# A change to a kernel

A Trainium2 kernel in raw Bass. Each change is traced through the code before it is run; then its result is given, and at the end why.

## The inputs

From the reference program:

~~~python
kernel_name = 'mk_xattn_ffn_d1_seqx_r2_6e580a'
~~~

The reference program's inputs, by name, type and shape:

~~~text
x: float32 [4, 2048, 512]
ctx_1024: float32 [4, 154, 512]
L0_xattn_Wq: float32 [512, 512]
L0_xattn_bq: float32 [512]
L0_xattn_Wk: float32 [512, 512]
L0_xattn_bk: float32 [512]
L0_xattn_Wv: float32 [512, 512]
L0_xattn_bv: float32 [512]
L0_xattn_Wo: float32 [512, 512]
L0_xattn_bo: float32 [512]
L0_ffn_w1: float32 [2048, 512]
L0_ffn_conv_w: float32 [2048, 1, 3]
L0_ffn_conv_b: float32 [2048]
L0_ffn_w2: float32 [512, 2048]
~~~

## The kernel

This version passes the check below. Parts that the changes do not touch are left out, as marked.

~~~python
from contextlib import ExitStack
import concourse.bass as bass
from concourse import mybir
ALU = mybir.AluOpType
ACT = mybir.ActivationFunctionType
AX = mybir.AxisListType
F32 = mybir.dt.float32
F16 = mybir.dt.float16
F8 = mybir.dt.float8e4
P = 128
HALF = 1536.0
ROUND = 1.5 * 2.0 ** 23
WS = 256.0
# ... lines 14 to 17 left out
def build(nc, x, ctx_in, Wq, bq, Wk, bk, Wv, bv, Wo, bo, w1, conv_w, conv_b, w2, out):
    NBATCH, L, D = x.shape
    S = ctx_in.shape[1]
    CH = w1.shape[0]
    HD = 32
    NG = D // P
    J = P // HD
    H = NG * J
    KT = D // P
    CT = CH // P
    TB = 512
    TT = TB // P
    BPB = L // TB
    NB = NBATCH * BPB
# ... lines 32 to 35 left out
    PAIR = 2 * S
# ... lines 37 to 39 left out
    xf = x.rearrange("b l d -> (b l) d")
    of = out.rearrange("b l d -> (b l) d")
# ... lines 42 to 44 left out
    fx_d = nc.dram_tensor("fx_scratch", (3 * NB + 1, D), F32).ap()
    def at(t, per, k):
        return t * per + k
    with ExitStack() as ctx:
        def sb(name, shape, dt):
            return ctx.enter_context(nc.sbuf_tensor(name, shape, dt))
        def sem(name):
            return ctx.enter_context(nc.semaphore(name))
# ... lines 53 to 68 left out
        csum2 = sb("csum2", [1, D], F16)
# ... lines 70 to 72 left out
        kB = sb("kB", [P, NG, J * S], F16)
# ... lines 74 to 83 stand in the diff
        xqT = sb("xqT", [P, KT, TB], F16)
        srow = sb("srow", [P, TB], F32)
        h = sb("h", [P, CT // 2, TB, 2], F32)
        GW = TB + 2
# ... lines 88 to 96 left out
        st1 = sb("st1", [P, TT, 6], F32)
        mv1 = sb("mv1", [P, TT, 2], F32)
        nw1 = sb("nw1", [P, 4, TT], F32)
        nb1 = sb("nb1", [P, TT], F32)
        st2 = sb("st2", [P, TT, 6], F32)
        mv2 = sb("mv2", [P, TT, 2], F32)
# ... lines 103 to 109 stand in the diff
        negm = sb("negm", [P, TT, H], F16)
        negmT = sb("negmT", [H, TB], F16)
        ps = ctx.enter_context(nc.psum_tensor("ps", [P, 8, 512], F32))
        A = [ps[:, i, :] for i in range(6)]
        F = [ps[:, 6 + i, :] for i in range(2)]
        TURN = [A[0], A[1], A[4], A[5]]
        OT = [A[5], A[4], F[0], F[1]]
        OB = [A[4], A[5], F[0], F[1]]
# ... lines 118 to 131 left out
        fhq = xnf[:, 896:1024].bitcast(F16)[:, 0:CT * NF].rearrange("p (c t) -> p c t", c=CT)
# ... lines 133 to 135 left out
        fmv = xnf[0:N3, 1160:1162]
# ... lines 137 to 142 stand in the diff
            if s == NB:
                return A[4 + i % 2]
# ... lines 145 to 150 stand in the diff
            bank = A[4] if k < 2 else A[5] if s == NB - 1 else F[0]
            return bank.bitcast(F16)[:, (k % 2) * TB:(k % 2 + 1) * TB]
        def row_bank(s):
            return F[0] if s == NB - 1 else A[2]
# ... lines 155 to 158 left out
        def hlq(i):
            return osb[:, i, :].bitcast(F16)[:, 0:2 * D:2]
# ... lines 161 to 188 left out
        su_tp = sem("su_tp")
# ... lines 190 to 206 left out
        w_bias = sem("w_bias")
        csum_ok = sem("csum_ok")
        kb_in = sem("kb_in")
        kv_in = sem("kv_in")
        x_in = sem("x_in")
        ln1 = sem("ln1")
        pw1 = sem("pw1")
        xn_ok = sem("xn_ok")
        xt_ok = sem("xt_ok")
        xth = sem("xth")
        xtl = sem("xtl")
        q_ok = sem("q_ok")
        qh_ok = sem("qh_ok")
        ql_ok = sem("ql_ok")
        q_in = sem("q_in")
        sq_ok = sem("sq_ok")
        mx_ok = sem("mx_ok")
        mt_ok = sem("mt_ok")
        mtc = sem("mtc")
        m_in = sem("m_in")
# ... lines 227 to 232 left out
        ah_ok = sem("ah_ok")
# ... lines 234 to 239 stand in the diff
        dgs_ok = sem("dgs_ok")
# ... lines 241 to 244 left out
        fx_out = [sem("fx_out_even"), sem("fx_out_odd")]
# ... lines 246 to 263 left out
        r2c = sem("r2c")
# ... lines 265 to 268 left out
        out_ok = sem("out_ok")
        stored = sem("stored")
# ... lines 271 to 286 left out
        TAP = Share((0, 1, 2, 3, 4, 5, 6, 8, 9, 10, 11, 12, 13, 14, 15), last=(0, 2, 3, 5, 6, 8, 9, 11, 12, 14))
        SCALE = Share(tuple(range(CT)), last_but_one=(0, 1, 3, 4, 6, 7, 9, 10, 12, 14), last=(1, 4, 7, 10, 12, 14))
        EARLY = 4
# ... lines 290 to 295 stand in the diff
            a = 3 * KT + 3 * (u // 2) + 2 * (u % 2)
# ... lines 297 to 305 left out
        def _(sp):
# ... lines 307 to 310 left out
            for i, W in enumerate((Wk, Wq, Wv, Wo)):
# ... lines 312 to 316 left out
            sp.wait_ge(bias_ok, 3)
# ... lines 318 to 328 stand in the diff
                sp.dma_start(w1nat[:, c], w1.rearrange("(c p) k -> p c k", p=P)[:, c]).then_inc(w_in[k], 16)
# ... lines 330 to 333 left out
            def store_v(b):
                if b < 0:
                    for bb in range(NBATCH):
                        sp.dma_start(v_d[bb * S + P:(bb + 1) * S, :], vsb[bb * HD:bb * HD + S1, V_AT[0], :]).then_inc(v_out[0], 16)
                else:
                    sp.dma_start(v_d[b * S:b * S + P, :], vsb[:, V_AT[b + 1], :]).then_inc(v_out[1], 16)
            def fetch_kb(b):
                for j in range(J):
                    sp.dma_start(kB[j * HD:(j + 1) * HD, :, j * S:(j + 1) * S],
                                 kh_d[j * HD:(j + 1) * HD, :, bass.ds(b * S, S)]).then_inc(kb_in, 16)
            def fetch_k(b):
                for j in range(J):
                    for part, src_d in enumerate((kh_d, kh_d, kl_d)):
                        sp.dma_start(kst[part * HD:(part + 1) * HD, j:H:J, 0:S],
                                     src_d[j * HD:(j + 1) * HD, :, bass.ds(b * S, S)]).then_inc(kv_in, 16)
            def fetch_v(b):
                sp.dma_start(va[:, :, 0:HD], v_d[bass.ds(b * S, P), :].rearrange("s (h d) -> s h d", h=H)).then_inc(kv_in, 16)
                for j in range(J):
                    sp.dma_start(vt[j * HD:j * HD + S1, :, j * HV:j * HV + HD],
                                 v_d[bass.ds(b * S + P, S1), :].rearrange("s (g j d) -> s g j d", g=NG, j=J)[:, :, j, :]
                                 ).then_inc(kv_in, 16)
            def slot(s, m, batch_of):
                do_q, do_a, do_f, do_m = stages(s)
# ... lines 357 to 370 stand in the diff
                    store_v(-1)
# ... lines 372 to 374 left out
                elif do_q:
                    if s >= 3:
# ... lines 377 to 384 stand in the diff
                        sp.wait_ge(pv_ok, at(s, NS, NS))
# ... lines 386 to 393 left out
                if do_q:
# ... lines 395 to 398 left out
                    for j in range(J):
                        for part, which in enumerate((0, 1, 0)):
                            sp.dma_start(qs[part * HD:(part + 1) * HD, j:H:J, :],
                                         qhl[j * HD:(j + 1) * HD, which, :, :]).then_inc(q_in, 16)
                if s == -1:
                    sp.wait_ge(su_kvh, 2 * NG + 3)
# ... lines 405 to 418 stand in the diff
                    for b in (2, 3):
                        sp.wait_ge(su_kvh, 2 * NG + 2 + b)
                        store_v(b)
                if s == NB:
                    for q in fx_out:
                        sp.wait_ge(q, 16 * NB)
                    sp.wait_ge(xqt_ok, KT * NB)
                    for bb in range(NBATCH):
                        sp.dma_start(fxr[9 * bb:9 * bb + 9, :], fx_d[12 * bb:12 * bb + 9, :]).then_inc(fx_in, 16)
                        sp.dma_start(fx2[3 * bb:3 * bb + 3, :], fx_d[12 * bb:12 * bb + 9, :].rearrange("(m r) d -> m r d", r=3)[:, 1, :]
                                     ).then_inc(fx_in, 16)
                if s == NB + 1:
                    sp.wait_ge(stored, 64 * (NB - 1))
                    sp.wait_ge(fx_dve, 26)
                    for bb in range(NBATCH):
                        sp.dma_start(of.rearrange("(n t) d -> n t d", t=TB)[4 * bb:4 * bb + 3, TB - 1, :],
                                     fx2[3 * bb:3 * bb + 3, :]).then_inc(stored, 16)
# ... lines 436 to 442 stand in the diff
            sp.wait_ge(stored, 64 * (NB - 1) + 16 * NBATCH + 16 * TT)
        @block.gpsimd
        def _(pool):
# ... lines 446 to 482 left out
            for j in range(J):
                gp.memset(vt[j * HD:j * HD + S1, :, j * HV + HD:(j + 1) * HV], 1.0).then_inc(const_ok, 1)
                one_by_one()
            gp.memset(kst[3 * HD:3 * HD + 1, :, 0:S], 1.0).then_inc(const_ok, 1)
            one_by_one()
# ... lines 488 to 494 stand in the diff
                        pool.wait_ge(fx_dve, 3)
                        gp.tensor_tensor(fnw[:, 1:2], fnw[:, 0:1], mhalf[0:N3, 0:1], ALU.pow).then_inc(fx_pw, 1)
                    if do_f and c in TAP.pool(s):
                        pool.wait_ge(c1_ok, at(s, CT, c + 1 - CT))
                        right = g[:, c % 4, 2:TB + 2]
                        gp.tensor_tensor(right, right, cw[:, c, 2:3].to_broadcast([P, TB]), ALU.mult).then_inc(c2m_ok, 1)
                        pool.wait_ge(c2m_ok, TAP.done(s, c))
                        gp.tensor_tensor(hc(c), hc(c), right, ALU.add).then_inc(c2p_ok, 1)
                def scaled(tiles):
# ... lines 504 to 512 stand in the diff
            slots(slot)
        @block.tensor
        def _(pe):
            mm, tp = nc.tensor.matmul, nc.tensor.transpose
            pe.wait_ge(const_ok, 1)
            for _ in range(WARM):
                mm(F[0], onesh[:, 0:P], onesh[:], start=True, stop=True)
# ... lines 520 to 551 left out
            for u in range(2 * NG):
# ... lines 553 to 562 left out
                cols = slice(half * PAIR, (half + 1) * PAIR)
# ... lines 564 to 580 left out
            def v_main(b, ns=range(len(V_TERMS) + 1)):
                bank = A[4 + (b == 2)]
# ... lines 583 to 593 left out
            def w1_turn(c):
# ... lines 595 to 599 left out
                bank = halves(F[c % 2], 512)
# ... lines 601 to 609 left out
            def w2_turn(c):
# ... lines 611 to 616 left out
                bank = halves(A[4 + c % 2], 512)
# ... lines 618 to 627 left out
            def slot(s, m, batch_of):
                do_q, do_a, do_f, do_m = stages(s)
# ... lines 630 to 633 left out
                def score(i):
                    gi, j = divmod(i, J + 1)
                    bank = A[i % 2]
                    if i < 2:
# ... lines 638 to 644 stand in the diff
                        pe.wait_ge(e_ok, at(s, NS, i - 1))
                    first = m == 0
                    if j < J:
                        hh = gi * J + j
                        r = mm(bank, kst[:, hh, 0:P], qs[0:3 * HD + 1, hh, :], start=True, stop=True)
                        if first:
                            r = mm(bank[:, 0:S], identh[:], maskk[:], start=False, stop=True, skip_group_check=True)
# ... lines 652 to 750 left out
                def project_out(i, k):
                    if i == 0 and k != 1:
                        pe.wait_ge(al_ok, at(s, NG, max(k + 1, 2)))
                    bank = OB[i]
                    for a, part in ((0, ah), (0, al), (1, ah)):
                        mm(bank, part(k)[:, i * P:(i + 1) * P], WoT[:, a, k, :], start=k == 0 and a == 0 and part is ah, stop=False)
                    if k == KT - 1:
                        mm(bank, onesh[0:2, 0:P], brow[:], start=False, stop=True).then_inc(op_ok, 1)
                def query_scores(i, k):
# ... lines 760 to 766 left out
                    if n >= 2:
                        pe.wait_ge(mx_ok, at(s, 16, 16 + n - 1))
                    masked = mq == 0 and i < 2
                    for half in range(2):
                        bank = A[2 * (n % 2) + half][:, 0:PAIR]
                        r = mm(bank, qhl[:, 0, k, i * P:(i + 1) * P], kB[:, k, half * PAIR:(half + 1) * PAIR],
                               start=True, stop=not masked)
# ... lines 774 to 791 stand in the diff
                        r.then_inc(xqt_ok, 1)
                def spread_row():
                    pe.wait_ge(dgs_ok, at(s, 1, 1))
                    if s == NB - 1:
                        pe.wait_ge(r2c, at(s, 1, 0))
                    for i in range(TT):
                        r = mm(row_bank(s)[:, i * P:(i + 1) * P], qm1[:, 0, i:i + 1].to_broadcast([P, P]), identf[:], start=True, stop=True)
# ... lines 799 to 811 left out
                def mm2(i, cs=range(CT)):
                    bank = ybank(s, i)
                    if cs[0] == 0:
                        if i == 0:
                            pe.wait_ge(hq_ok, at(s, CT, -CT))
                        if do_a and s != NB - 1:
                            if i < 3:
                                pe.wait_ge(x2_ok, at(s, TT, (1, 2, 4)[i]))
                            else:
                                pe.wait_ge(out_ok, at(s, 4, 2 - 8))
                        elif s == NB and i >= 2:
                            pe.wait_ge(out_ok, at(s, 4, i - 1 - 8))
                        mm(bank, negh[0:1, :], csum2[:], start=True, stop=False)
                    for c in cs:
                        r = mm(bank, hq(c)[:, i * P:(i + 1) * P], w2T[:, c, :], start=False, stop=c == CT - 1)
                    if cs[-1] == CT - 1:
                        r.then_inc(y_ok, 1)
# ... lines 829 to 896 left out
                for n in range(0 if s == NB - 1 else TT * NG):
                    if do_q:
# ... lines 899 to 902 left out
                        w2_colsum(n)
# ... lines 904 to 913 stand in the diff
                        mm(ybank(s, i), negh[0:1, :], csum2[:], start=True, stop=False)
# ... lines 915 to 919 left out
                                r.then_inc(y_ok, 1)
# ... lines 921 to 927 stand in the diff
                    spread_row()
# ... lines 929 to 932 left out
        def _(act):
            def copy(o, i, **kw):
                return nc.scalar.activation(o, i, ACT.Copy, **kw)
            n = 0
            for k in range(KT):
                for half in range(2):
                    act.wait_ge(su_tp, n + 1)
                    copy(ctxT[:, 0, k, half * PAIR:(half + 1) * PAIR], TURN[n % 4][:, 0:PAIR]).then_inc(su_hi, 1)
                    n += 1
            def weight_high(n):
                w, k = divmod(n - 2 * KT, KT)
                WT, ws = ((WkT, WS), (WqT, QS), (WvT, WS), (WoT, WS))[w]
                act.wait_ge(su_tp, n + 1)
                copy(WT[:, 0, k, :], TURN[n % 4][:, :], scale=ws).then_inc(su_hi, 1)
# ... lines 947 to 957 left out
            def v_copy(b):
                bank = A[5] if b in (-1, 2) else A[4]
# ... lines 960 to 988 left out
            def slot(s, m, batch_of):
                do_q, do_a, do_f, do_m = stages(s)
# ... lines 991 to 995 left out
                def neighbours(c):
                    first = G0 + (c % 4) * GW
                    last = first + TB
# ... lines 999 to 1005 left out
                def tap0(c):
# ... lines 1007 to 1010 left out
                    nc.scalar.activation(hc(c), g[:, c % 4, 0:TB], ACT.Identity, bias=cb[:, c:c + 1],
                                         scale=cw[:, c, 0:1]).then_inc(c0_ok, 1)
# ... lines 1013 to 1018 left out
                def srow_copy():
                    act.wait_ge(sr_ok, at(s, 1, 1))
                    copy(srow[:], row_bank(s)).then_inc(src, 1)
                def rounded(c):
# ... lines 1023 to 1027 left out
                    copy(hq(c), hc(c), bias=HALF).then_inc(hq_ok, 1)
                def rounded_late(c):
                    act.wait_ge(u_ok if c in SCALE.pool(s - 1) else v_ok, SCALE.done(s - 1, c))
                    copy(hq(c), hc(c), bias=HALF).then_inc(hq_ok, 1)
                def normalise1(first):
                    if first == 0:
                        act.wait_ge(ln1, at(s, 7, 14))
                    if first:
                        pass
                    elif do_a:
                        act.wait_ge(xt_ok, at(s, KT, KT))
# ... lines 1039 to 1058 stand in the diff
                if s == -1:
                    for u in range(2 * NG):
# ... lines 1061 to 1068 left out
                for c in range(CT + 1):
                    if s == NB and c == 8:
                        act.wait_ge(fx_dve, 12)
                        nc.scalar.activation(fxq, fxr, ACT.Copy, bias=HALF, scale=fq[:, 3:4]).then_inc(fx_act, 1)
                    if s == NB and c == 11:
                        act.wait_ge(fx_pe, 2)
                        copy(fxT.rearrange("p k t -> p (k t)"), halves(A[0], KT * N3)).then_inc(fx_act, 1)
                        copy(fsr, A[1][:, 0:N3]).then_inc(fx_act, 1)
# ... lines 1077 to 1085 left out
                    if do_m and s != NB + 1:
                        for k in range(EARLY + 2 * c, min(EARLY + 2 * c + 2, CT)):
                            rounded_late(k)
# ... lines 1089 to 1096 stand in the diff
                    if do_f and do_a and c > LASTU:
                        for k in SILUS[c - LASTU - 1]:
                            silu(k)
                    if do_f and not do_a and c >= 4:
                        silu(c - 4)
                if do_f:
# ... lines 1103 to 1117 left out
                if s == NB:
                    act.wait_ge(fx_dve, 25)
                    copy(fhq, fh, bias=HALF).then_inc(fx_act, 1)
                if do_q:
                    for k in range(NG):
                        q_high(k)
                if s == -1:
# ... lines 1125 to 1133 stand in the diff
                if do_f:
                    r2_copy()
                if s == 1:
# ... lines 1137 to 1145 stand in the diff
                        rounded(c)
# ... lines 1147 to 1161 stand in the diff
                if do_a:
# ... lines 1163 to 1168 left out
        def _(dve):
# ... lines 1170 to 1172 left out
            ve.tensor_scalar(osb[0:1, 0:3, :], osb[0:1, 0:3, :], WS, None, ALU.mult).then_inc(bias_ok, 1)
# ... lines 1174 to 1178 left out
            ve.tensor_tensor(bl[:, 1:3], osb[0:1, 1:3, :], kvrow[0:1, :, :], ALU.subtract).then_inc(bias_ok, 1)
# ... lines 1180 to 1203 left out
            def w_abssum(w, i):
                dve.wait_ge(w_in[i], 16 * (w + 1))
                ve.tensor_reduce(wsum[:, i * 4:(i + 1) * 4], w_part(i).rearrange("p (c k) -> p c k", k=D), AX.X, ALU.add,
                                 apply_absolute_value=True).then_inc(w_abs, 1)
# ... lines 1208 to 1223 left out
            def w1_bias():
                dve.wait_ge(w_cs, 1)
                ve.tensor_copy(bias1[:], F[0][:, 0:CT]).then_inc(w_bias, 1)
            def rsqrt(sem_, s_off, per, base, nw):
                ve.tensor_tensor(nw[:, 2, :], nw[:, 1, :], nw[:, 1, :], ALU.mult).then_inc(sem_, 1)
                dve.wait_ge(sem_, at(s_off, per, base + 1))
                ve.scalar_tensor_tensor(out=nw[:, 3, :], in0=nw[:, 2, :], scalar=-0.5, in1=nw[:, 0, :],
                                        op0=ALU.mult, op1=ALU.mult).then_inc(sem_, 1)
                dve.wait_ge(sem_, at(s_off, per, base + 2))
                ve.scalar_tensor_tensor(out=nw[:, 2, :], in0=nw[:, 3, :], scalar=1.5, in1=nw[:, 1, :],
                                        op0=ALU.add, op1=ALU.mult).then_inc(sem_, 1)
                dve.wait_ge(sem_, at(s_off, per, base + 3))
            def slot(s, m, batch_of):
                do_q, do_a, do_f, do_m = stages(s)
# ... lines 1238 to 1244 stand in the diff
                    dve.wait_ge(ln1, at(s, 7, 8))
                    ve.memset(tick[:], 0.0)
                    for i in range(TT):
                        r = ve.bn_aggr(mv1[:, i, :], st1[:, i, :])
                    r.then_inc(ln1, 1)
                    dve.wait_ge(ln1, at(s, 7, 9))
                    ve.tensor_scalar(nw1[:, 0, :], mv1[:, :, 1], EPS, None, ALU.add).then_inc(ln1, 1)
                def norm1():
# ... lines 1253 to 1256 left out
                    ve.scalar_tensor_tensor(out=nb1[:], in0=mv1[:, :, 0], scalar=-1.0, in1=nw1[:, 2, :],
                                            op0=ALU.mult, op1=ALU.mult).then_inc(ln1, 1)
                def dequant(c):
                    if c >= 4:
                        dve.wait_ge(c2p_ok if c - 4 in TAP.pool(s) else c2_ok, TAP.done(s, c - 4))
                    if c == 0:
                        dve.wait_ge(src, at(s, 1, 0))
                    dve.wait_ge(h1_ok, at(s, CT, c + 1 - CT))
                    ve.scalar_tensor_tensor(out=g[:, c % 4, 1:TB + 1], in0=F[(c + 1) % 2], scalar=bias1[:, c:c + 1],
                                            in1=srow[:], op0=ALU.add, op1=ALU.mult).then_inc(g_ok, 1)
# ... lines 1267 to 1329 left out
                def taps(c):
                    dve.wait_ge(c0_ok, at(s, CT, c + 1 - CT))
                    ve.scalar_tensor_tensor(out=hc(c), in0=g[:, c % 4, 1:TB + 1], scalar=cw[:, c, 1:2],
                                            in1=hc(c), op0=ALU.mult, op1=ALU.add).then_inc(c1_ok, 1)
                    if c in TAP.dve(s):
                        dve.wait_ge(c1_ok, at(s, CT, c + 1 - CT))
                        ve.scalar_tensor_tensor(out=hc(c), in0=g[:, c % 4, 2:TB + 2], scalar=cw[:, c, 2:3],
                                                in1=hc(c), op0=ALU.mult, op1=ALU.add).then_inc(c2_ok, 1)
                def absmax(k):
                    dve.wait_ge(si_ok, at(s, CT, 8 * (k + 1) - CT))
                    ve.tensor_reduce((pm, r2)[k][:], h[:, 4 * k:4 * k + 4].rearrange("p a t e -> p t a e"), AX.XY, ALU.max,
                                     apply_absolute_value=True).then_inc(pm_ok, 1)
# ... lines 1342 to 1344 left out
                def absmax_last(a, b, o):
                    dve.wait_ge(si_ok, at(s, CT, 2 * b - CT))
                    ve.tensor_reduce(o[:], h[:, a:b].rearrange("p a t e -> p t a e"), AX.XY, ALU.max,
                                     apply_absolute_value=True).then_inc(pm_ok, 1)
# ... lines 1349 to 1364 left out
                def x_low(k):
                    dve.wait_ge(xth, at(s, KT, KT + k + 1))
                    ve.tensor_tensor(hl[:, 1, k, :], A[k], hl[:, 0, k, :], ALU.subtract).then_inc(xtl, 1)
                def q_low(k):
                    dve.wait_ge(qh_ok, at(s, NG, NG + k + 1))
                    ve.scalar_tensor_tensor(out=qhl[:, 1, k, :], in0=A[k], scalar=bqc[:, k:k + 1], in1=qhl[:, 0, k, :],
                                            op0=ALU.add, op1=ALU.subtract).then_inc(ql_ok, 1)
                def attention(k):
                    dve.wait_ge(pv_ok, at(s, NS, (J + 1) * (k + 1)))
                    ve.reciprocal(rz[:, k], opair(k)[:, :, :, HD]).then_inc(rz_ok, 1)
# ... lines 1375 to 1380 left out
                    ve.tensor_tensor(osb[:, k, :].rearrange("p (u e d) -> p u e d", u=2, d=HD), opair(k)[:, :, :, 0:HD],
                                     rz[:, k].unsqueeze(3).to_broadcast([P, 2, 2 * J, HD]), ALU.mult).then_inc(at_ok, 1)
                def at_low(k):
                    dve.wait_ge(ah_ok, at(s, NG, k + 1))
                    ve.tensor_tensor(al(k), OT[k], ah(k), ALU.subtract).then_inc(al_ok, 1)
                def residual(i):
# ... lines 1387 to 1405 stand in the diff
                def scaled(c):
# ... lines 1407 to 1449 stand in the diff
                            weight_low(n)
                        k_low(u)
                        if u in (2, 3):
                            norm1_part(2 * (u - 2))
                            norm1_part(2 * (u - 2) + 1)
# ... lines 1455 to 1459 left out
                    ve.tensor_scalar(bqc[:], bqc[:], QS, None, ALU.mult).then_inc(bias_ok, 1)
                for c in range(CT + 2):
# ... lines 1462 to 1470 left out
                    if s == NB and c in (10, 12, 14, 16):
                        result((c - 10) // 2)
                    if s == NB and c == 3:
                        fix_stats()
                    if s == NB and c == 7:
# ... lines 1476 to 1494 stand in the diff
                    if do_a and c in (4, 7, 10, 14):
# ... lines 1496 to 1516 left out
                if do_f and do_a:
                    absmax(1)
                    merge()
# ... lines 1520 to 1534 stand in the diff
                        if s == -1:
                            w_abssum(0, k)
                        q_low(k)
# ... lines 1538 to 1543 stand in the diff
                        scaled(c)
                    result(2)
                    for c in SCALE.dve(s)[3:]:
                        scaled(c)
                    result(3)
# ... lines 1549 to 1580 left out
~~~

## The check

Each version is built for the chip and then run in the instruction-level simulator with its race detector on. The run must end, and the outputs must be finite and agree with the reference within bounds. A version can fail by a data race, a semaphore race, a deadlock, NaN or inf, wrong values, a read of memory that it has not written, or a refusal by the build. The simulator fills memory that was never written with NaN and refuses most reads of bytes that still belong to an earlier tile.

## Change 1, to the kernel above

~~~diff
--- before.py
+++ after.py
@@ -74,10 +74,10 @@
         kst = sb("kst", [3 * HD + 1, H, SA], F16)
         va = sb("va", [P, H, HV], F32)
         vt = sb("vt", [P, NG, J * HV], F32)
-        xr = sb("xr", [P, 4, TT, D], F32)
+        xr = sb("xr", [P, 5, TT, D], F32)
         xn = sb("xn", [P, TT, D], F32)
         hl = sb("hl", [P, 2, KT, TB], F16)
-        qhl = sb("qhl", [P, 2, NG, TB], F16)
+        qhl = hl
         qs = sb("qs", [P, H, TB], F16)
         pexp = sb("pexp", [P, 3, TB], F32)
         osb = sb("osb", [P, NG, TB], F32)
@@ -103,7 +103,7 @@
         nw2 = sb("nw2", [P, 4, TT], F32)
         qm1 = sb("qm1", [P, 4, TT], F32)
         qm2 = sb("qm2", [P, 4, TT], F32)
-        qx = sb("qx", [P, 3, TT], F32)
+        qx = sb("qx", [P, TT], F32)
         qb = sb("qb", [P, 2, TT], F32)
         tick = sb("tick", [P, 1], F32)
         s2 = sb("s2", [P, 2, TT], F32)
@@ -137,6 +137,8 @@
         fnw = xnf[0:N3, 1164:1168]
         fq = xnf[0:N3, 1168:1172]
         fm2 = xnf[0:NF, 1176:1181]
+        def ring(t):
+            return xr[:, (t + 4) % 5]
         def ybank(s, i):
             if s == NB - 1:
                 return A[i]
@@ -145,6 +147,8 @@
             if s == NB + 1:
                 return (A[4], A[5], A[3], F[1])[i]
             return YB[i]
+        def centred(i):
+            return xn[:, 2 + i % 2, :]
         def halves(bank, n):
             return bank.bitcast(F16)[:, 0:n]
         def xq_half(s, k):
@@ -234,6 +238,10 @@
         al_ok = sem("al_ok")
         op_ok = sem("op_ok")
         x2_ok = sem("x2_ok")
+        bn_ok = sem("bn_ok")
+        ag_ok = sem("ag_ok")
+        zx_ok = sem("zx_ok")
+        za_ok = sem("za_ok")
         ln2 = sem("ln2")
         pw2 = sem("pw2")
         xq_ok = sem("xq_ok")
@@ -290,6 +298,8 @@
         def score_tiles(c):
             n = LASTU + 1
             return range(NS * c // n, NS * (c + 1) // n) if c < n else range(0)
+        MM2_LAST = [range(2 * n, 2 * n + 2) for n in range(7)] + [range(14, 15), range(15, 16)]
+        LATE = (TT - 1) * P
         TURNS = 2 * KT + 4 * KT
         WARM = 15
         def turns_ahead(u):
@@ -318,11 +328,10 @@
             low = hqb[0:1, 0:3, :]
             sp.dma_start(brow[1:2, :], low[:, 0]).then_inc(biaslo_in, 16)
             sp.dma_start(kvrow[1:2, :, :], low[:, 1:3]).then_inc(biaslo_in, 16)
-            def load_x(t, ring):
-                sp.dma_start(xr[:, ring], xf[bass.ds(t * TB, TB), :].rearrange("(i p) d -> p i d", p=P)
+            def load_x(t):
+                sp.dma_start(ring(t), xf[bass.ds(t * TB, TB), :].rearrange("(i p) d -> p i d", p=P)
                              ).then_inc(x_in, 16)
-            sp.wait_ge(su_tp, 2 * KT)
-            load_x(0, 0)
+            load_x(0)
             for k in range(NG):
                 sp.wait_ge(su_tp, 3 * KT + k * KT)
                 c = slice(k * CG, (k + 1) * CG)
@@ -357,14 +366,14 @@
                 def store_rows(rows=range(TT)):
                     for i in rows:
                         sp.wait_ge(out_ok, at(s, 4, i + 1 - 8))
-                        sp.dma_start(of[bass.ds((s - 2) * TB + i * P, P), :], xr[:, (m + 2) % 4, i, :]).then_inc(stored, 16)
+                        sp.dma_start(of[bass.ds((s - 2) * TB + i * P, P), :], ring(s - 2)[:, i, :]).then_inc(stored, 16)
                 if s == -1:
                     for q in k_out:
                         sp.wait_ge(q, 64)
                     sp.wait_ge(const_ok, CONSTS)
                     fetch_kb(0)
                     fetch_k(0)
-                    load_x(1, 1)
+                    load_x(1)
                     sp.wait_ge(su_kvh, 2 * NG + 1)
                     store_v(0)
                     sp.wait_ge(su_kvh, 2 * NG + 2)
@@ -377,8 +386,8 @@
                         sp.wait_ge(stored, at(s, 64, -128))
                     if s == 1:
                         sp.wait_ge(su_kv, 2 * NG + 1 + NBATCH)
-                    if s != 0:
-                        load_x(s + 1, (m + 1) % 4)
+                    if s + 2 < NB:
+                        load_x(s + 2)
                     if m == BPB - 1:
                         sp.wait_ge(sq_ok, at(s, 16, 16))
                         fetch_kb(batch_of + 1)
@@ -405,14 +414,15 @@
                     store_v(1)
                 if do_a:
                     sp.wait_ge(x2_ok, at(s, TT, TT))
-                    sp.dma_start(fx_d[bass.ds(3 * s, 2), :], xr[P - 2:P, m, TT - 1, :]).then_inc(fx_out[m % 2], 16)
+                    sp.dma_start(fx_d[bass.ds(3 * s, 2), :], ring(s)[P - 2:P, TT - 1, :]).then_inc(fx_out[m % 2], 16)
                     sp.dma_start(fx_d[3 * NB:3 * NB + 1, :] if s == 0 else fx_d[bass.ds(3 * s - 1, 1), :],
-                                 xr[0:1, m, 0, :]).then_inc(fx_out[m % 2], 16)
+                                 ring(s)[0:1, 0, :]).then_inc(fx_out[m % 2], 16)
                 if do_m and do_a:
                     store_rows(range(2 if late_results(s) else TT))
                 if do_q:
-                    sp.wait_ge(mtc, at(s, 1, 2))
-                    sp.dma_start(qs[3 * HD:3 * HD + 1, :, :], negmT[:]).then_inc(m_in, 16)
+                    for n, cols in enumerate((slice(0, LATE), slice(LATE, TB))):
+                        sp.wait_ge(mtc, at(s, 2, 3 + n))
+                        sp.dma_start(qs[3 * HD:3 * HD + 1, :, cols], negmT[:, cols]).then_inc(m_in, 16)
                 if late_results(s):
                     store_rows(range(2, TT))
                 if s == -1:
@@ -436,7 +446,7 @@
                     for i in range(TT):
                         sp.wait_ge(out_ok, at(s, 4, i + 1 - 8))
                         sp.dma_start(of[(s - 2) * TB + i * P:(s - 2) * TB + (i + 1) * P, :],
-                                     xr[:, (m + 2) % 4, i, :]).then_inc(stored, 16)
+                                     ring(s - 2)[:, i, :]).then_inc(stored, 16)
                 elif s == NB:
                     store_rows()
             slots(slot)
@@ -488,7 +498,7 @@
             def slot(s, m, batch_of):
                 do_q, do_a, do_f, do_m = stages(s)
                 for c in range(CT):
-                    if do_q and c == 5:
+                    if do_q and c == 0:
                         pool.wait_ge(ln1, at(s, 7, 10))
                         gp.tensor_tensor(nw1[:, 1, :], nw1[:, 0, :], mhalf[:], ALU.pow).then_inc(pw1, 1)
                     if s == NB and c == 4:
@@ -504,9 +514,9 @@
                     for c in tiles:
                         gp.tensor_tensor(hc(c), hc(c), r2[:], ALU.mult).then_inc(u_ok, 1)
                 if do_a:
-                    pool.wait_ge(ln2, at(s, 14, 3))
+                    pool.wait_ge(ln2, at(s, 10, 1))
                     gp.tensor_tensor(nw2[:, 1, :], nw2[:, 0, :], mhalf[:], ALU.pow).then_inc(pw2, 1)
-                    pool.wait_ge(ln2, at(s, 14, 14))
+                    pool.wait_ge(ln2, at(s, 10, 10))
                 if do_f:
                     pool.wait_ge(r2c, at(s, 1, 0))
                     scaled(SCALE.pool(s))
@@ -638,7 +648,7 @@
                         if i == 0:
                             pe.wait_ge(mx_ok, at(s, 16, 16))
                             pe.wait_ge(q_in, at(s, 192, 192))
-                            pe.wait_ge(m_in, at(s, 16, 16))
+                            pe.wait_ge(m_in, at(s, 32, 32))
                             if batch is not None:
                                 pe.wait_ge(kv_in, at(batch, 272, 272))
                     else:
@@ -774,18 +784,21 @@
                         if masked:
                             r = mm(bank, identh[:], maskq[:, i].unsqueeze(1).to_broadcast([P, 2, S]), start=False, stop=True)
                     r.then_inc(sq_ok, 1)
-                def turn_maxima():
-                    pe.wait_ge(mx_ok, at(s, 16, 32))
-                    bank = halves(A[0], TB)
-                    for i in range(TT):
+                def turn_maxima(tiles):
+                    last = tiles[-1] == TT - 1
+                    pe.wait_ge(mx_ok, at(s, 16, 16 + NG * (tiles[-1] + 1)))
+                    if not last and do_f:
+                        pe.wait_ge(r2c, at(s, 1, 0))
+                    bank = halves(A[0] if last else F[0], TB)
+                    for i in tiles:
                         r = tp(bank[0:H, i * P:(i + 1) * P], negm[:, i, :], identh[:])
                     r.then_inc(mt_ok, 1)
                 def turn_xq(ks):
                     for k in ks:
                         if k == 0:
                             pe.wait_ge(xq_ok, at(s, TT, TT))
-                        if k == 2 and do_f and s != NB - 1:
-                            pe.wait_ge(r2c, at(s, 1, 0))
+                        if k == 2 and do_q:
+                            pe.wait_ge(mtc, at(s, 2, 3))
                         bank = xq_half(s, k)
                         for i in range(TT):
                             r = tp(bank[:, i * P:(i + 1) * P], hlq(i)[:, k * P:(k + 1) * P], identh[:])
@@ -904,10 +917,14 @@
                     if do_a and do_m:
                         if n < 4:
                             mm2(2, range(8 + 2 * n, 10 + 2 * n))
-                        elif n < 12:
-                            mm2(3, range(2 * n - 8, 2 * n - 6))
-                    if do_a and n >= 12:
-                        turn_xq((n - 12,))
+                        elif n < 13:
+                            mm2(3, MM2_LAST[n - 4])
+                    if n == 13:
+                        turn_maxima(range(0, TT - 1))
+                    if do_a and n in (13, 14):
+                        turn_xq((n - 13,))
+                    if do_a and n == 15:
+                        turn_xq((2, 3))
                 if s == NB + 1:
                     pe.wait_ge(out_ok, at(s, 4, 4 - 12))
                     for i in range(TT):
@@ -921,7 +938,7 @@
                 if s == NB:
                     fix_mm2()
                 if do_q:
-                    turn_maxima()
+                    turn_maxima(range(TT - 1, TT))
                 if s == -1:
                     v_main(3)
                 if do_a and s != NB - 1:
@@ -1039,20 +1056,24 @@
                         if s != 0:
                             act.wait_ge(op_ok, at(s, TT, 0))
                     for i in range(first, first + 2):
-                        nc.scalar.activation(xn[:, i, :], xr[:, (m + 1) % 4, i, :], ACT.Identity, bias=nb1[:, i:i + 1],
+                        nc.scalar.activation(xn[:, i, :], ring(s + 1)[:, i, :], ACT.Identity, bias=nb1[:, i:i + 1],
                                              scale=nw1[:, 2, i:i + 1]).then_inc(xn_ok, 1)
                 def x_high(k):
                     act.wait_ge(xt_ok, at(s, KT, KT + k + 1))
                     if k == 0 and do_a:
-                        act.wait_ge(q_ok, at(s, NG, NG))
+                        act.wait_ge(q_in, at(s, 192, 192))
+                        act.wait_ge(sq_ok, at(s, 16, 16))
                     copy(hl[:, 0, k, :], A[k]).then_inc(xth, 1)
                 def q_high(k):
-                    act.wait_ge(q_ok, at(s, NG, NG + k + 1))
-                    if k == 0 and do_a:
-                        act.wait_ge(q_in, at(s, 192, 192))
+                    act.wait_ge(q_ok, at(s, NG, 2 * NG))
                     if s == -1 and k == 0:
                         act.wait_ge(bias_ok, 4)
                     nc.scalar.activation(qhl[:, 0, k, :], A[k], ACT.Identity, bias=bqc[:, k:k + 1]).then_inc(qh_ok, 1)
+                def centre(i):
+                    act.wait_ge(ag_ok, at(s, TT, i + 1))
+                    if i >= 2:
+                        act.wait_ge(za_ok, at(s, TT, i - 1))
+                    nc.scalar.activation(centred(i), ring(s)[:, i, :], ACT.Identity, bias=mv2[:, i, 0:1], scale=-1.0).then_inc(zx_ok, 1)
                 def at_high(k):
                     act.wait_ge(ot_ok, at(s, NG, k + 1))
                     copy(ah(k), OT[k]).then_inc(ah_ok, 1)
@@ -1089,8 +1110,8 @@
                     if do_f and c >= 1:
                         neighbours(c - 1)
                         tap0(c - 1)
-                    if do_q and do_a and c in (10, 11):
-                        normalise1(2 * (c - 10))
+                    if do_q and do_a and c in (9, 10):
+                        normalise1(2 * (c - 9))
                     if do_q and c == LASTU + 1:
                         for k in range(KT):
                             x_high(k)
@@ -1125,9 +1146,11 @@
                     v_copy(1)
                     for i in range(KT):
                         w_round(0, i)
-                if s == 0:
-                    for i in range(KT):
+                for i in range(TT):
+                    if s == 0:
                         w2_half(i)
+                    if do_a:
+                        centre(i)
                 if s == 1:
                     for c in range(CT // 2):
                         w2_copy(c)
@@ -1137,9 +1160,9 @@
                     for c in range(CT // 2, CT):
                         w2_copy(c)
                 if do_a:
-                    act.wait_ge(ln2, at(s, 14, 14))
+                    act.wait_ge(ln2, at(s, 10, 10))
                     for i in range(TT):
-                        nc.scalar.activation(hlq(i), xr[:, m, i, :], ACT.Identity, bias=qb[:, 1, i:i + 1],
+                        nc.scalar.activation(hlq(i), ring(s)[:, i, :], ACT.Identity, bias=qb[:, 1, i:i + 1],
                                              scale=qm1[:, 3, i:i + 1]).then_inc(xq_ok, 1)
                 if do_f and s != NB - 1:
                     for c in range(EARLY if do_a else CT):
@@ -1147,15 +1170,18 @@
                 if s == 1:
                     act.wait_ge(w_cs, 2)
                     copy(csum2[:], F[1][0:1, :]).then_inc(csum_ok, 1)
-                if do_a:
-                    for k in range(KT):
+                if do_q:
+                    act.wait_ge(mt_ok, at(s, 2, 3))
+                    if do_a:
+                        act.wait_ge(m_in, at(s, 32, 32))
+                    copy(negmT[:, 0:LATE], halves(F[0], TB)[0:H, 0:LATE]).then_inc(mtc, 1)
+                for k in range(KT):
+                    if do_a:
                         act.wait_ge(xqt_ok, at(s, KT, k + 2 - k % 2))
                         copy(xqT[:, k, :], xq_half(s, k)).then_inc(xqc, 1)
-                if do_q:
-                    act.wait_ge(mt_ok, at(s, 1, 2))
-                    if do_a:
-                        act.wait_ge(m_in, at(s, 16, 16))
-                    copy(negmT[:], halves(A[0], TB)[0:H, :]).then_inc(mtc, 1)
+                    if do_q and k == KT - 2:
+                        act.wait_ge(mt_ok, at(s, 2, 4))
+                        copy(negmT[:, LATE:TB], halves(A[0], TB)[0:H, LATE:TB]).then_inc(mtc, 1)
                 if s == -1:
                     v_copy(2)
                     v_copy(3)
@@ -1238,7 +1264,7 @@
                 def norm1_part(i):
                     if i == 0:
                         dve.wait_ge(x_in, at(s, 16, 32))
-                    r = ve.bn_stats(st1[:, i, :], xr[:, (m + 1) % 4, i, :])
+                    r = ve.bn_stats(st1[:, i, :], ring(s + 1)[:, i, :])
                     if i == TT - 1:
                         r.then_inc(ln1, 1)
                 def norm1_stats():
@@ -1387,19 +1413,20 @@
                     if i == 0 and do_m:
                         dve.wait_ge(fx_out[m % 2], at(s, 16, -16 * (m % 2)))
                     dve.wait_ge(op_ok, at(s, TT, i + 1))
-                    ve.scalar_tensor_tensor(out=xr[:, m, i, :], in0=OB[i], scalar=1.0 / WS, in1=xr[:, m, i, :],
+                    ve.scalar_tensor_tensor(out=ring(s)[:, i, :], in0=OB[i], scalar=1.0 / WS, in1=ring(s)[:, i, :],
                                             op0=ALU.mult, op1=ALU.add).then_inc(x2_ok, 1)
                     dve.wait_ge(x2_ok, at(s, TT, i + 1))
-                    ve.bn_stats(st2[:, i, :], xr[:, m, i, :])
-                    ve.tensor_reduce(qx[:, 0, i:i + 1], xr[:, m, i, :], AX.X, ALU.max)
-                    r = ve.tensor_reduce(qx[:, 1, i:i + 1], xr[:, m, i, :], AX.X, ALU.min)
-                    if i == TT - 1:
-                        r.then_inc(ln2, 1)
+                    ve.bn_stats(st2[:, i, :], ring(s)[:, i, :]).then_inc(bn_ok, 1)
+                    dve.wait_ge(bn_ok, at(s, TT, i + 1))
+                    ve.bn_aggr(mv2[:, i, :], st2[:, i, :]).then_inc(ag_ok, 1)
+                def centred_max(i):
+                    dve.wait_ge(zx_ok, at(s, TT, i + 1))
+                    ve.tensor_reduce(qx[:, i:i + 1], centred(i), AX.X, ALU.max, apply_absolute_value=True).then_inc(za_ok, 1)
                 def maximum(i, k):
                     n = i * NG + k
                     dve.wait_ge(sq_ok, at(s, 16, 16 + n + 1))
                     if n == 0 and do_a:
-                        dve.wait_ge(mt_ok, at(s, 1, 1))
+                        dve.wait_ge(mt_ok, at(s, 2, 2))
                     banks = ps[:, 2 * (n % 2):2 * (n % 2) + 2, 0:PAIR].rearrange("p b (e s) -> p b e s", s=S)
                     ve.tensor_reduce(negm[:, i, k * J:(k + 1) * J].rearrange("p (b e) -> p b e", b=2), banks,
                                      AX.X, ALU.max, negate=True).then_inc(mx_ok, 1)
@@ -1407,43 +1434,35 @@
                     dve.wait_ge(r2c, at(s, 1, 0))
                     ve.tensor_tensor(hc(c), hc(c), r2[:], ALU.mult).then_inc(v_ok, 1)
                 def norm2():
-                    dve.wait_ge(ln2, at(s, 14, 1))
-                    ve.memset(tick[:], 0.0)
-                    for i in range(TT):
-                        r = ve.bn_aggr(mv2[:, i, :], st2[:, i, :])
-                    r.then_inc(ln2, 1)
-                    dve.wait_ge(ln2, at(s, 14, 2))
+                    dve.wait_ge(ag_ok, at(s, TT, TT))
                     ve.tensor_scalar(nw2[:, 0, :], mv2[:, :, 1], EPS, None, ALU.add).then_inc(ln2, 1)
-                    ve.tensor_tensor(qx[:, 0, :], qx[:, 0, :], mv2[:, :, 0], ALU.subtract)
-                    ve.tensor_tensor(qx[:, 1, :], mv2[:, :, 0], qx[:, 1, :], ALU.subtract).then_inc(ln2, 1)
-                    dve.wait_ge(ln2, at(s, 14, 4))
-                    ve.tensor_tensor(qx[:, 2, :], qx[:, 0, :], qx[:, 1, :], ALU.max).then_inc(ln2, 1)
                 def quantise():
                     dve.wait_ge(pw2, at(s, 1, 1))
-                    rsqrt(ln2, s, 14, 5, nw2)
+                    rsqrt(ln2, s, 10, 1, nw2)
                     if s != 0:
                         dve.wait_ge(sr_ok, at(s, 1, 0))
-                    ve.tensor_tensor(qm1[:, 0, :], qx[:, 2, :], nw2[:, 2, :], ALU.mult).then_inc(ln2, 1)
-                    dve.wait_ge(ln2, at(s, 14, 9))
+                    dve.wait_ge(za_ok, at(s, TT, TT))
+                    ve.tensor_tensor(qm1[:, 0, :], qx[:], nw2[:, 2, :], ALU.mult).then_inc(ln2, 1)
+                    dve.wait_ge(ln2, at(s, 10, 5))
                     ve.tensor_scalar(qm1[:, 1, :], qm1[:, 0, :], EPS, None, ALU.max).then_inc(ln2, 1)
-                    dve.wait_ge(ln2, at(s, 14, 10))
+                    dve.wait_ge(ln2, at(s, 10, 6))
                     ve.reciprocal(qm1[:, 2, :], qm1[:, 1, :]).then_inc(ln2, 1)
                     ve.tensor_scalar(qm1[:, 0, :], qm1[:, 1, :], mw[:, 0, 3:4], None, ALU.mult).then_inc(dgs_ok, 1)
-                    dve.wait_ge(ln2, at(s, 14, 11))
+                    dve.wait_ge(ln2, at(s, 10, 7))
                     ve.scalar_tensor_tensor(out=qm1[:, 3, :], in0=qm1[:, 2, :], scalar=QMAX, in1=nw2[:, 2, :],
                                             op0=ALU.mult, op1=ALU.mult).then_inc(ln2, 1)
-                    dve.wait_ge(ln2, at(s, 14, 12))
+                    dve.wait_ge(ln2, at(s, 10, 8))
                     ve.scalar_tensor_tensor(out=qb[:, 0, :], in0=mv2[:, :, 0], scalar=-1.0, in1=qm1[:, 3, :],
                                             op0=ALU.mult, op1=ALU.mult).then_inc(ln2, 1)
-                    dve.wait_ge(ln2, at(s, 14, 13))
+                    dve.wait_ge(ln2, at(s, 10, 9))
                     ve.tensor_scalar(qb[:, 1, :], qb[:, 0, :], HALF, None, ALU.add).then_inc(ln2, 1)
                 def result(i):
                     if i == 0 and not do_a:
                         dve.wait_ge(fx_out[m % 2], at(s, 16, -16 * (m % 2)))
                     dve.wait_ge(y_ok, at(s, TT, i + 1 - 2 * TT))
                     bank = ybank(s, i)
-                    ve.scalar_tensor_tensor(out=xr[:, (m + 2) % 4, i, :], in0=bank, scalar=s2[:, m % 2, i:i + 1],
-                                            in1=xr[:, (m + 2) % 4, i, :], op0=ALU.mult, op1=ALU.add).then_inc(out_ok, 1)
+                    ve.scalar_tensor_tensor(out=ring(s - 2)[:, i, :], in0=bank, scalar=s2[:, m % 2, i:i + 1],
+                                            in1=ring(s - 2)[:, i, :], op0=ALU.mult, op1=ALU.add).then_inc(out_ok, 1)
                 if s == -1:
                     for u in range(2 * NG):
                         for n in turns_ahead(u):
@@ -1476,19 +1495,23 @@
                         fix_quantise()
                     if s == NB and c == 14:
                         fix_conv()
-                    if do_f:
-                        if c < CT:
-                            dequant(c)
-                        if c >= 2:
-                            taps(c - 2)
-                    if do_q and do_a and 2 <= c < 2 + TT:
-                        norm1_part(c - 2)
-                    if do_q and do_a and c == 6:
+                    if do_q and do_a and c == 0:
+                        norm1_part(0)
+                    if do_q and do_f and c == 13:
+                        x_low(0)
+                        x_low(1)
+                    if do_f and c < CT:
+                        dequant(c)
+                    if do_q and do_a and c == 1:
+                        for i in range(1, TT):
+                            norm1_part(i)
                         norm1_stats()
-                    if do_q and do_a and c == 8:
+                    if do_q and do_a and c == 2:
                         norm1()
+                    if do_f and c >= 2:
+                        taps(c - 2)
                     if do_q and c == 13:
-                        for k in range(KT):
+                        for k in range(2 if do_f else 0, KT):
                             x_low(k)
                     if s == 0 and c == 13:
                         w_scales(1)
@@ -1520,15 +1543,16 @@
                 if do_a:
                     residual(0)
                     residual(1)
+                    centred_max(0)
                     residual(2)
+                    centred_max(1)
+                    residual(3)
+                    norm2()
                 if do_f:
                     scales2()
                 if do_a:
-                    residual(3)
-                    norm2()
-                if do_a and do_m:
-                    result(0)
-                if do_a:
+                    centred_max(2)
+                    centred_max(3)
                     quantise()
                 if do_q:
                     for k in range(NG):
@@ -1538,6 +1562,7 @@
                 if s == -1:
                     w_scales(0)
                 if do_a and do_m:
+                    result(0)
                     result(1)
                 if s == NB - 1:
                     for c in SCALE.dve(s)[:3]:
~~~

### Trace

1. Hunks in order.
 - Buffers: `xr` 4→5 slots; `qhl = hl`; `qx` to [P, TT].
 - Helpers: `ring(t)` = slot (t+4)%5; `centred(i)` = xn rows 2,3.
 - Semaphores `bn_ok`, `ag_ok`, `zx_ok`, `za_ok`; constants MM2_LAST, LATE.
 - SP: `load_x(t)` loses its `su_tp` wait, and slot s loads tile s+2 on `x_in`. Stores and fx copies use `ring`. Two `m_in` DMAs per slot.
 - Pool: pow at c==0; `ln2` has 10 per slot.
 - PE: `m_in` 32; `turn_maxima(tiles)` on F[0] or A[0]; `turn_xq` waits `mtc`; the n loop is rearranged.
 - ACT: `ring`, `x_high`/`q_high` waits, `centre`, split `negmT` copy.
 - DVE: `residual`, `centred_max`, `norm2`, `quantise`, `result`; early norm1 and `x_low`.

2. Space. With D = 512 (a bank-wide row) and TT = 4, one more `xr` slot adds 4·512·4 = 8192 B. Dropping `qhl` frees 2·4·512·2 = 8192 B. `qx` shrinks by 32 B. The net is -32 B, so space closes.

3. Does `qhl = hl` overwrite an operand in use? `q_high(k)` writes row 0 only after `q_ok >= at(s, NG, 2*NG)`, so all four projections that read `hl` are finished. `q_low` follows `qh_ok`. The next slot's `x_high(0)` waits `q_in >= at(s,192,192)` and `sq_ok >= at(s,16,16)`. These are the totals of slots -1..s-1, so the DMA and PE readers of the old q are finished. `x_low` follows `xth`. These lines close it.

4. Ring reuse. Slot s loads tile s+2 into the place of tile s-3. Tile s-3 is stored in slot s-1, and `stored >= at(s,64,-128)` equals 64 for each of slots 2..s-1. At s=3: 64, the store of tile 0. At s=14: 768, slots 2..13. Slots 0..2 load tiles 2, 3 and 4 into places 1, 2 and 3, which no x tile held before. Tile 0 takes place 4, which is new. Any setup aliases of `xr` are in lines left out. The data reuse closes on the `stored` wait.

5. Count of `x_in`. Tile 0 is loaded in setup, tile 1 in slot -1, and tile s+2 in slot s. The reader is `dve.wait_ge(x_in, at(s, 16, 32))`, reached at c==0 of slot s and needing tile s+1.
 - Slot -1 waits 16. Load 1 is issued after the `k_out` waits. The k results depend on DVE's setup loop: its u=2 turn runs `norm1_part(0)`, hence the wait for 16, before the later `k_low` turns. That wait is ordered before load 1.
 - Slot 0 waits 32 for tile 1, yet SP now issues `load_x(2)` in slot 0. At s=0 neither `if s >= 3` nor `if s == 1` applies, and nothing printed in slot -1 makes SP wait on `x_in` after load 1.
 - Slot 7 waits 144 for tile 8, issued in slot 6. `load_x(9)` is issued at the head of slot 7 behind `stored >= 320`. That count is of the stores and not of `x_in`; load 8's first consumer wait is this one.
 - The last is slot 13, waiting 240 for tile 14, with load 15 possibly in flight.

6. Does anything order load s+2 behind load s+1? Both go from SP. The Trainium skill's DMA page says completion is not FIFO per issuing engine, and that two DMAs in flight sharing one semaphore can satisfy a wait before the earlier has landed, because the later one's engine increments fill the count. In slot 0, unless a line left out orders load 2 behind load 1, 16 from load 0 plus a mix of loads 1 and 2 reaches 32. The old code issued load s+1 in slot s and waited for every increment issued. The other counts, `q_in`, `m_in` and `stored`, still cover all issued transfers, and `fx_out` is split into even and odd for this kind of overlap. The `x_in` wait can be met by different increments, and `bn_stats` then reads `ring(s + 1)` without a guarantee. This is a finding.

7. The maxima counts. There are two `mt_ok` per slot: ACT waits 2s+3 and 2s+4, and DVE waits 2s+2 for the previous slot. `mtc` gives 2s+3 for the first half, matching `at(s, 2, 3 + n)`. `m_in` totals 32 per slot. For n=13 `turn_maxima(range(0,3))` waits for 12 maxima of its slot, all from scores issued at n≤11. F[0] was read by `residual(2)`, which precedes the maxima on DVE. `xq_half` for k≥2 reuses F[0] after `mtc >= at(s,2,3)`. These close for slots with do_q.

8. Is `if n == 13: turn_maxima(...)` guarded elsewhere? The loop is `for n in range(0 if s == NB - 1 else TT * NG)`, at slot-body indentation, with `if do_q:` inside. At s = NB it runs 16 trips while do_q is false. The call waits `mx_ok >= 16*NB + 28`. Maxima come 16 per slot from slots -1..NB-2, 16·NB in all. PE would therefore wait for ever at slot NB. Lines 899 to 902 are left out; only a jump there could avoid it. Second finding, much later in the run.

9. `centred` rows. In a q slot ACT has passed `xt_ok` for all four transposes before `centre(0)` overwrites xn. `centre(2)` and `centre(3)` wait `za_ok` 1 and 2, so a row is read before reuse. `quantise` waits `za_ok` TT before ln2 reaches 10, and ACT waits for that before the next `normalise1`. At slot NB the fix DMAs wait `xqt_ok` KT·NB, behind the same chain. It closes.

10. `ln2`. `norm2` gives 1, `rsqrt` 2..4, then 5, 6, 7, 8, 9 and 10. The waits `base+1..3` with base 1 are 2, 3, 4, and the rest match. Each `bn_aggr` follows its own `bn_ok`. max|x-mean| equals the larger of max-mean and mean-min, so the value is unchanged.

11. Early norm1. Pool's c==0 wait for `ln1` needs DVE through `dequant(1)`, which has no Pool wait because c<4. DVE's `norm1` at c==2 then finds `pw1`. No cycle. `x_low(0)` before `dequant(13)` depends on LASTU, which is in lines left out; it stays undecided.

12. Ranking. The `x_in` overlap starts in slot 0 as printed; where no wait orders the two loads, an ordering-based detector meets it on any schedule, so likely first. The `mx_ok` hang comes only at slot NB, after sixteen slots. The forecast is a semaphore race on `x_in`, with the hang behind it.

Verdict before the run: it fails with a semaphore race (chance of passing: 4 in 100).

### Result

The version failed with a semaphore race.

~~~text
SemaphoreRace: SP (I-201) increments semaphore 137:x_in from 64 to 80 and is not ordered after DVE (I-16448)'s wait for it >= 64, which can be met by SP (I-178) (incremented it to 64) and also by this update: on hardware the wait may pass after either.
~~~

## Trying a fix

Step 6 holds: SP I-178 is load 3, I-201 is `load_x(4)`, and DVE I-16448 is slot 2's `x_in` wait for 64. Each load must wait for its predecessor's full count. Step 8's unguarded `turn_maxima`, a separate fault, gets its `do_q` guard too.

~~~diff
--- before.py
+++ after.py
@@ -330,4 +330,6 @@
             sp.dma_start(kvrow[1:2, :, :], low[:, 1:3]).then_inc(biaslo_in, 16)
             def load_x(t):
+                if t:
+                    sp.wait_ge(x_in, 16 * t)
                 sp.dma_start(ring(t), xf[bass.ds(t * TB, TB), :].rearrange("(i p) d -> p i d", p=P)
                              ).then_inc(x_in, 16)
@@ -920,5 +922,5 @@
                         elif n < 13:
                             mm2(3, MM2_LAST[n - 4])
-                    if n == 13:
+                    if do_q and n == 13:
                         turn_maxima(range(0, TT - 1))
                     if do_a and n in (13, 14):
~~~

Before load t, SP now waits for `x_in` 16·t, all earlier loads, so its increment is ordered after those that DVE counted. SP waits only on DMAs it has already issued, so no cycle arises, and totals stay the same. The guard removes the `mx_ok` wait for 16·NB + 28 that slot NB cannot meet. Bank use through `YB` and the place of `LASTU` rest on left-out lines and remain the main risk. Chance of passing: 72 in 100.

The patched version passed the check.

The pass confirms that the two edits together clear the race and that slot NB ends; the guard was not run alone, and the patched version was not run on a chip. The patch cures the count fault: no later load is issued until the earlier ones have landed. It keeps the early load but gives up two x loads in flight. The cause's "must wait for its predecessor's full count" is too strong: one semaphore per load in flight would also do.

## Why change 1 failed

Two rules are broken, and the first decides the reported race. Where DMAs that each add 16 share a semaphore, an increment that a wait did not count must be ordered after that wait, or after the increments which it counted; this is the message's rule with its second safe case. A wait must also ask for no more than the increments that are made, which `turn_maxima` at slot NB broke.

Before, slot s loaded tile s+1 from slot 1 on, so DVE's wait covered every load issued; the next came behind SP's `mtc` wait.

A chip could be harmed. The Trainium skill's DMA page says that a later DMA on a shared semaphore can fill the count, so `bn_stats` could read a tile before it has landed (not run).

The trace in hindsight. Step 6 decided it, with the right cause. The message names a pair in slot 2; step 12's "starts in slot 0" is not borne out, since an unordered pair in slot 0 would have been reported first, and some of SP's lines are left out. A count is false too: step 12 places the hang "after sixteen slots", but with NB = 16 slots -1 to 15 precede slot NB, which is seventeen.

Step 8's second fault recounts correctly: a wait of 16·NB + 28 against 16·NB maxima. The patched version has `if do_q and n == 13`, so it lacks that fault; the hang itself was not run, and lines 899 to 902 are left out. Step 11's doubt over `x_low(0)` rested on left-out lines; the patched version keeps that order and did not deadlock. Step 4 left possible setup aliases of `xr` open; the pass shows none that the checker objects to.

To carry over. When a prefetch is moved one iteration earlier, check whether its DMA shares a completion semaphore with a load still being waited for. Count the increments that may be in flight at that wait, and see whether the later load is ordered after the wait or after the increments that it counts.
